# A change to a kernel

A Trainium2 kernel in Tile for eight cores. Each change is traced through the code before it is run; then its result is given, and at the end why.

## The inputs

From the reference program:

~~~python
kernel_name = 'mk_prb_d1_jaxref_r8_2837e1'
~~~

The reference program's inputs, by name, type and shape, before any split over the cores:

~~~text
L0_attn_hidden_states: bfloat16 [8, 512, 128]
L0_attn_Wq: bfloat16 [128, 128]
L0_attn_bq: bfloat16 [128]
L0_attn_Wk: bfloat16 [128, 128]
L0_attn_bk: bfloat16 [128]
L0_attn_Wv: bfloat16 [128, 128]
L0_attn_bv: bfloat16 [128]
L0_attn_Wo: bfloat16 [128, 128]
L0_attn_bo: bfloat16 [128]
L0_attn_Wpk: bfloat16 [128, 128]
L0_attn_bpk: bfloat16 [128]
L0_attn_Wpq: bfloat16 [128, 128]
L0_attn_bpq: bfloat16 [128]
L0_attn_rel_emb: bfloat16 [64, 128]
L0_attn_ln_g: bfloat16 [128]
L0_attn_ln_b: bfloat16 [128]
L0_ffn_router_w: bfloat16 [8, 128]
L0_ffn_w1_w: bfloat16 [8, 512, 128]
L0_ffn_w1_b: bfloat16 [8, 512]
L0_ffn_w2_w: bfloat16 [8, 128, 512]
L0_ffn_w2_b: bfloat16 [8, 128]
L0_ffn_wg_w: bfloat16 [8, 512, 128]
L0_ffn_wg_b: bfloat16 [8, 512]
~~~

## The kernel

This version passes the check below.

~~~python
import ml_dtypes
import numpy as np
import concourse.bass as bass
from concourse import mybir
BF = mybir.dt.bfloat16
F32 = mybir.dt.float32
ACTF = mybir.ActivationFunctionType
ALU = mybir.AluOpType
AX = mybir.AxisListType
NH, HD, S, H = 16, 8, 512, 128
E, F = 8, 512
SCALE = float(1.0 / np.sqrt(np.float32(24.0)))
BUCKET_POS = [32, 33, 34, 35, 36, 37, 38, 39, 40, 41, 42, 43, 44, 45, 46, 47, 48, 49, 50, 50, 51, 51, 52, 52, 53, 53,
              54, 54, 55, 55, 55, 56, 56, 56, 57, 57, 57, 58, 58, 58, 59, 59, 59, 59, 60, 60, 60, 60, 61, 61, 61, 61,
              61, 62, 62, 62, 62, 62]
BUCKET_NEG = [32, 31, 30, 29, 28, 27, 26, 25, 24, 23, 22, 21, 20, 19, 18, 17, 16, 15, 14, 14, 13, 13, 12, 12, 11, 11,
              10, 10, 9, 9, 9, 8, 8, 8, 7, 7, 7, 6, 6, 6, 5, 5, 5, 5, 4, 4, 4, 4, 3, 3, 3, 3, 3, 2, 2, 2, 2, 2, 1, 1,
              1, 1, 1, 1]
def bucket(delta):
    if delta >= 0:
        return BUCKET_POS[delta] if delta < len(BUCKET_POS) else 63
    return BUCKET_NEG[-delta] if -delta < len(BUCKET_NEG) else 0
UZ = 383
UY = 191
WZ = 368
WY = 176
GROUPS = [(0, 0), (0, 1), (1, 0), (1, 1)]
def make_consts():
    p = np.arange(128)
    h, d = p % 16, p // 16
    parts = {}
    parts["ident"] = np.eye(128)
    oh1 = np.zeros((128, UZ))
    for u in range(UZ):
        oh1[bucket(191 - u), u] = 1
    oh2 = np.zeros((128, UY))
    for u in range(UY):
        oh2[bucket(u - 95), u] = 1
    parts["oh1"] = oh1
    parts["oh2"] = oh2
    perm = np.zeros((128, 128))
    for i in range(128):
        perm[(i % 16) * 8 + i // 16, i] = 1
    parts["perm"] = perm
    n1 = 256 + UZ + UY
    for t in range(2):
        sb_, ra, rb = [], [], []
        for rot in range(2):
            sel = np.zeros((128, 128))
            r8 = np.zeros((128, 128))
            m63 = np.zeros((128, 128))
            m0 = np.zeros((128, 128))
            for i in range(128):
                if h[i] // 8 == t:
                    base = ((h[i] % 8) * 16 + 32 * rot) % 128
                    sel[i, base + d[i]] = 1
                    r8[i, base + 8] = 1
                    m63[i, base + 9: base + 12] = 1
                    m0[i, base + 12: base + 15] = 1
            sb_.append(sel)
            ra.append((r8, m63))
            rb.append((r8, m0))
        parts["S%d" % t] = np.concatenate([sb_[0], sb_[0], sb_[1], sb_[1]], 1)
        parts["A%d" % t] = np.concatenate([0 * sb_[0], ra[0][1], ra[1][1], ra[1][0]], 1)
        parts["B%d" % t] = np.concatenate([rb[0][0], rb[0][1], rb[1][1]], 1)
    row = p % 16
    mm = np.zeros((128, 128))
    ind = np.zeros((128, 256))
    k = np.arange(128)
    x = np.arange(256) - 64
    for i in range(128):
        r = row[i]
        if r < 8:
            mm[i] = 1
        elif 9 <= r <= 11:
            s = r - 9
            mm[i] = (k // 32 == s)
            ind[i] = (x >= 32 * s + 96)
        elif 12 <= r <= 14:
            s = r - 11
            mm[i] = (k // 32 == s)
            ind[i] = (x < 32 * s - 64)
    parts["mmid"] = mm
    parts["ind"] = ind
    parts["dmask"] = (15 - p[:, None] // 8 == np.arange(16)[None, :]).astype(np.float64)
    off = {}
    cur = 0
    cols = []
    for n, a in parts.items():
        off[n] = (cur, a.shape[1])
        cur += a.shape[1]
        cols.append(a)
    cb = np.concatenate(cols, 1).astype(ml_dtypes.bfloat16)
    cf = np.zeros((128, 3), np.float32)
    for par in range(2):
        cf[:, par] = ((p // 16) % 2 == par)
    cf[:, 2] = (row == 8)
    return cb, off, cf, n1
def make_buckets():
    q = np.arange(512).reshape(4, 128).T[:, :, None]
    d = q - np.arange(512)[None, None, :]
    tab = np.array([bucket(x) for x in range(-511, 512)])
    a = np.concatenate([tab[d + 511].reshape(128, 2048), np.tile(np.arange(64), (128, 1))], 1)
    return a.astype(ml_dtypes.bfloat16)
Z_MIN, Z_MAX = 1e-20, 1e33
def input_shard_spec():
    return {"L0_attn_hidden_states": (("core_a", "core_b", "hbm"), None, None)}
def ppos(c, q):
    if c == 0:
        return q + 64
    if c == 1:
        return q if q < 64 else (q + 704 if q < 320 else q + 256)
    if c == 2:
        return q + 1792 if q < 192 else (q + 1344 if q < 448 else q + 2048)
    return q + 1984
PIECES = [(0, 0, 512), (1, 0, 64), (1, 64, 320), (1, 320, 512), (2, 0, 192), (2, 192, 448), (2, 448, 512),
          (3, 0, 512)]
def kernel(tc, ins, outs):
    nc = tc.nc
    cbn, off, cfn, n1 = make_consts()
    cb_d = nc.inline_tensor(cbn, name="const_bf")
    cf_d = nc.inline_tensor(cfn, name="const_f32")
    ix_d = nc.inline_tensor(make_buckets(), name="const_buckets")
    g = {k.replace("L0_", ""): v for k, v in ins.items()}
    out = outs[0]
    with tc.sbuf_pool(name="sb", bufs=1) as sb, \
            tc.sbuf_pool(name="wk", bufs=3) as wk, \
            tc.sbuf_pool(name="pp", bufs=10) as pp, \
            tc.sbuf_pool(name="w2p", bufs=2) as w2p, \
            tc.sbuf_pool(name="wp", bufs=6) as wp, \
            tc.sbuf_pool(name="yp", bufs=2) as yp, \
            tc.sbuf_pool(name="zp", bufs=10) as zp, \
            tc.psum_pool(name="pu", bufs=4) as pu, \
            tc.tile_pool(name="dr", bufs=1, space=bass.MemoryType.DRAM) as dr, \
            tc.manual_schedule():
        def T(shape, dt, name):
            return sb.tile(shape, dt, name=name, tag=name)
        def unit():
            return pu.tile([128, 2, 512], F32, name="unit", tag="unit")
        def bank(dt=F32, n=512):
            return pu.tile([128, 2 * n], dt, name="unit", tag="unit")[:, 0:n]
        rel = T([64, 128], BF, "rel")
        xt = T([128, 4, 128], BF, "xt")
        cb = T([128, cbn.shape[1]], BF, "cb")
        cf = T([128, 3], F32, "cf")
        lng = T([64, 128], BF, "lng")
        lnb = T([64, 128], BF, "lnb")
        W = {n: T([128, 128], BF, n) for n in ["Wq", "Wk", "Wpk", "Wpq", "Wv", "Wo"]}
        cols = T([128, 4], BF, "cols")
        rows = T([1, 3, 128], BF, "rows")
        rwn = T([8, 128], BF, "rwn")
        b2 = T([8, 128], BF, "b2")
        bn_ = T([32, 2, 128], BF, "bn")
        nc.sync.dma_start(out=xt[:], in_=g["attn_hidden_states"][0].rearrange("(p c) d -> p c d", p=128))
        nc.scalar.dma_start(out=rel[:], in_=g["attn_rel_emb"][:, :])
        nc.sync.dma_start(out=cb[:, 0:n1], in_=cb_d[:, 0:n1])
        nc.scalar.dma_start(out=W["Wk"][:], in_=g["attn_Wk"][:, :])
        nc.gpsimd.dma_start(out=rwn[:], in_=g["ffn_router_w"][:, :])
        nc.gpsimd.dma_start(out=bn_[:, 0, :], in_=g["ffn_wg_b"].rearrange("e (c p) -> (e c) p", p=128))
        nc.gpsimd.dma_start(out=bn_[:, 1, :], in_=g["ffn_w1_b"].rearrange("e (c p) -> (e c) p", p=128))
        nc.scalar.dma_start(out=W["Wq"][:], in_=g["attn_Wq"][:, :])
        nc.scalar.dma_start(out=lng[:], in_=g["attn_ln_g"][None, :].to_broadcast([64, 128]))
        nc.scalar.dma_start(out=lnb[:], in_=g["attn_ln_b"][None, :].to_broadcast([64, 128]))
        nc.scalar.dma_start(out=W["Wpk"][:], in_=g["attn_Wpk"][:, :])
        nc.scalar.dma_start(out=W["Wpq"][:], in_=g["attn_Wpq"][:, :])
        ones = T([1, 512], BF, "ones")
        nc.vector.memset(ones[:], 1.0)
        onesq = T([128, 128], BF, "onesq")
        nc.vector.memset(onesq[:], 1.0)
        epsc = T([128, 8], F32, "epsc")
        nc.vector.memset(epsc[:], -0.5)
        warm = T([1, 1], F32, "warm")
        nc.scalar.activation(warm[:], epsc[0:1, 0:1], ACTF.Gelu)
        wT = {}
        def load_expert(e):
            for n in ("wg", "w1"):
                wT[n, e] = wp.tile([128, 1, 512], BF, name=n, tag=n)
                nc.sync.dma_start_transpose(wT[n, e][:], g["ffn_%s_w" % n][e])
            wT["w2", e] = wp.tile([128, 4, 128], BF, name="w2", tag="w2")
            nc.sync.dma_start_transpose(wT["w2", e][:], g["ffn_w2_w"][e])
        def C(n, rows_=128):
            o, w = off[n]
            return cb[0:rows_, o:o + w]
        rst = T([64, 6], F32, "rst")
        rmv = T([64, 2], F32, "rmv")
        st = T([128, 4, 6], F32, "st")
        mv = T([128, 4, 2], F32, "mv")
        rve = T([64, 1], F32, "rve")
        ve = T([128, 4], F32, "ve")
        rrs = T([64, 1], F32, "rrs")
        rs = T([128, 4], F32, "rs")
        for c in range(4):
            nc.vector.bn_stats(st[:, c, :], xt[:, c, :])
        for c in range(4):
            nc.vector.bn_aggr(mv[:, c, :], st[:, c, :])
        nc.vector.tensor_scalar(ve[:], mv[:, :, 1], 1e-5, None, op0=ALU.add)
        nc.gpsimd.tensor_tensor(out=rs[:], in0=ve[:], in1=epsc[:, 0:4], op=ALU.pow)
        nc.vector.bn_stats(rst[:], rel[:])
        nc.vector.bn_aggr(rmv[:], rst[:])
        nc.vector.tensor_scalar(rve[:], rmv[:, 1:2], 1e-5, None, op0=ALU.add)
        nc.gpsimd.tensor_tensor(out=rrs[:], in0=rve[:], in1=epsc[0:64, 0:1], op=ALU.pow)
        nc.gpsimd.dma_start(out=cols[:, 0:1], in_=g["attn_bq"][:, None])
        nc.gpsimd.dma_start(out=cols[:, 1:2], in_=g["attn_bk"][:, None])
        nc.gpsimd.dma_start(out=rows[:, 0, :], in_=g["attn_bpk"][None, :])
        nc.gpsimd.dma_start(out=rows[:, 1, :], in_=g["attn_bpq"][None, :])
        V1 = T([128, 4, 16, 32], BF, "V1")
        NBK = 4
        BKs = [T([128, 32 * 32 + 16], BF, "BK%d" % i) for i in range(NBK)]
        load_expert(0)
        nc.sync.dma_start(out=cb[:, n1:], in_=cb_d[:, n1:])
        load_expert(1)
        load_expert(2)
        nc.sync.dma_start(out=b2[:], in_=g["ffn_w2_b"][:, :])
        nc.sync.dma_start(out=cf[:], in_=cf_d[:, :])
        nc.sync.dma_start(out=W["Wv"][:], in_=g["attn_Wv"][:, :])
        nc.sync.dma_start(out=W["Wo"][:], in_=g["attn_Wo"][:, :])
        nc.sync.dma_start(out=cols[:, 2:3], in_=g["attn_bv"][:, None])
        nc.sync.dma_start(out=rows[:, 2, :], in_=g["attn_bo"][None, :])
        Wp = {}
        for n in ("Wk", "Wq"):
            Wp[n] = T([128, 128], BF, n + "p")
            nc.scalar.copy(Wp[n][:].rearrange("c (d h) -> c h d", d=8), W[n][:].rearrange("c (h d) -> c h d", d=8))
        xn = T([128, 4, 128], BF, "xn")
        for c in range(4):
            nc.vector.tensor_scalar(xn[:, c, :], xt[:, c, :], mv[:, c, 0:1], rs[:, c:c + 1],
                                    op0=ALU.subtract, op1=ALU.mult)
        pT2 = bank(BF, 1024)
        for c in range(4):
            nc.tensor.transpose(pT2[:, 128 * c:128 * c + 128], xt[:, c, :], C("ident"))
        nc.tensor.transpose(pT2[:, 512:520], rwn[:], C("ident", 8)[:, 0:8])
        nc.tensor.transpose(pT2[:, 520:552], bn_[:, 0, :], C("ident", 32)[:, 0:32])
        nc.tensor.transpose(pT2[:, 552:584], bn_[:, 1, :], C("ident", 32)[:, 0:32])
        pT = bank(BF, 1024)
        for c in range(4):
            nc.tensor.transpose(pT[:, 128 * c:128 * c + 128], xn[:, c, :], C("ident"))
        xnT = T([128, 512], BF, "xnT")
        xnN = T([128, 512], BF, "xnN")
        xnP = xnN[:].rearrange("p (a r) -> p r a", r=16)
        nc.vector.tensor_copy(xnT[:], pT[:, 0:512])
        xTr = T([128, 584], BF, "xTr")
        nc.scalar.copy(xTr[:], pT2[:, 0:584])
        nc.vector.tensor_copy(xnN[:].rearrange("q (p c) -> q p c", c=4),
                              pT[:, 0:512].rearrange("q (c p) -> q p c", c=4))
        re0 = T([64, 128], F32, "re0")
        nc.vector.tensor_scalar(re0[:], rel[:], rmv[:, 0:1], rrs[:, 0:1], op0=ALU.subtract, op1=ALU.mult)
        nc.vector.tensor_tensor(out=re0[:], in0=re0[:], in1=lng[:], op=ALU.mult)
        reb = T([64, 128], BF, "reb")
        nc.vector.tensor_tensor(out=reb[:], in0=re0[:], in1=lnb[:], op=ALU.add)
        rwT = xTr[:, 512:520]
        bgf = T([128, 64], F32, "bgf")
        nc.vector.tensor_copy(bgf[:], xTr[:, 520:584])
        lgt = T([128, 4, 8], F32, "lgt")
        mx = T([128, 4, 8], F32, "mx")
        ex = T([128, 4, 8], F32, "ex")
        gt = T([128, 4, 8], F32, "gt")
        gtb = T([128, 4, 8], BF, "gtb")
        pl = bank()
        for c in range(4):
            nc.tensor.matmul(pl[:, 8 * c:8 * c + 8], lhsT=xTr[:, 128 * c:128 * c + 128], rhs=rwT, start=True, stop=True)
        nc.tensor.matmul(pl[:, 32:40], lhsT=onesq[:], rhs=rwT, start=True, stop=True)
        lg = T([128, 5, 8], F32, "lg")
        nc.vector.tensor_copy(lg[:], pl[:, 0:40].rearrange("p (c e) -> p c e", c=5))
        mrs = T([128, 4], F32, "mrs")
        nc.vector.tensor_tensor(out=mrs[:], in0=mv[:, :, 0], in1=rs[:], op=ALU.mult)
        lg2 = T([128, 2, 4, 8], F32, "lg2")
        nc.vector.tensor_tensor(out=lg2[:, 0], in0=lg[:, 0:4, :], in1=rs[:, :, None].to_broadcast([128, 4, 8]),
                                op=ALU.mult)
        nc.vector.tensor_tensor(out=lg2[:, 1], in0=lg[:, 4:5, :].to_broadcast([128, 4, 8]),
                                in1=mrs[:, :, None].to_broadcast([128, 4, 8]), op=ALU.mult)
        nc.vector.tensor_tensor(out=lgt[:], in0=lg2[:, 0], in1=lg2[:, 1], op=ALU.subtract)
        for c in range(4):
            nc.vector.max(mx[:, c, :], lgt[:, c, :])
        nc.vector.tensor_tensor(out=ex[:], in0=lgt[:], in1=mx[:, :, 0:1].to_broadcast([128, 4, 8]), op=ALU.subtract)
        nc.scalar.activation(ex[:], ex[:], ACTF.Tanh, scale=0.5)
        nc.gpsimd.memset(V1[:], 1.0)
        for b in BKs:
            nc.gpsimd.memset(b[:], 0.0)
        def gates():
            sm = T([128, 4], F32, "sm")
            den = T([128, 4, 8], F32, "den")
            nc.vector.tensor_scalar(den[:], ex[:], -1.0, 1.0, op0=ALU.mult, op1=ALU.add)
            nc.vector.reciprocal(den[:], den[:])
            nc.vector.scalar_tensor_tensor(out=ex[:], in0=ex[:], scalar=1.0, in1=den[:], op0=ALU.add, op1=ALU.mult)
            nc.vector.reduce_sum(sm[:], ex[:], axis=AX.X)
            nc.vector.reciprocal(sm[:], sm[:])
            mk = T([128, 4, 8], F32, "mk")
            nc.vector.tensor_tensor(out=mk[:], in0=lgt[:], in1=mx[:, :, 1:2].to_broadcast([128, 4, 8]), op=ALU.is_ge)
            nc.vector.tensor_tensor(out=gt[:], in0=ex[:], in1=mk[:], op=ALU.mult)
            nc.vector.tensor_tensor(out=gt[:], in0=gt[:], in1=sm[:, :, None].to_broadcast([128, 4, 8]), op=ALU.mult)
            nc.vector.tensor_copy(gtb[:], gt[:])
        pE = T([128, UZ + UY], BF, "pE")
        pkE = pE[:, 0:UZ]
        pqE = pE[:, UZ:UZ + UY]
        p_d = dr.tile([128, UZ + UY], BF, name="p_d", tag="p_d")
        pcol = T([128, 2], F32, "pcol")
        reT = T([128, 64], BF, "reT")
        pos = T([64, 256], BF, "pos")
        def pos1():
            pr = bank(BF, 1024)
            nc.tensor.transpose(pr[:, 0:64], reb[:], C("ident", 64)[:, 0:64])
            yield
            nc.scalar.copy(reT[:], pr[:, 0:64])
        def pos2():
            ppo = bank()
            for i, n in enumerate(["Wpk", "Wpq"]):
                o = ppo[0:64, 128 * i:128 * i + 128]
                nc.tensor.matmul(o, lhsT=reT[:], rhs=W[n][:], start=True, stop=False)
                nc.tensor.matmul(o, lhsT=ones[:, 0:64], rhs=rows[:, i, :], start=False, stop=True)
            yield
            nc.scalar.copy(pos[:].rearrange("p (i d h) -> p i h d", i=2, d=8),
                           ppo[0:64, 0:256].rearrange("p (i h d) -> p i h d", i=2, d=8))
        def pos3():
            pe = unit()
            nc.tensor.matmul(pe[:, 0, 0:UZ], lhsT=pos[:, 0:128], rhs=C("oh1", 64), start=True, stop=True)
            nc.tensor.matmul(pe[:, 1, 0:UY], lhsT=pos[:, 128:256], rhs=C("oh2", 64), start=True, stop=True)
            yield
            nc.scalar.copy(pkE, pe[:, 0, 0:UZ])
            nc.scalar.copy(pqE, pe[:, 1, 0:UY])
            nc.sync.dma_start(out=p_d[:, :], in_=pE[:])
            nc.vector.tensor_copy(pcol[:, 0:1], pqE[:, UY - 1:UY])
            nc.vector.tensor_copy(pcol[:, 1:2], pqE[:, 0:1])
        colf = T([128, 4], F32, "colf")
        kp = T([128, 512], BF, "kp")
        qp = T([128, 512], BF, "qp")
        q_d = dr.tile([16, 128, 32], BF, name="q_d", tag="q_d")
        k_d = dr.tile([16, 128, 32], BF, name="k_d", tag="k_d")
        BQc = T([128, 16, 32], BF, "BQc")
        BKc = T([128, 16, 32], BF, "BKc")
        def kq1():
            pcl = bank()
            nc.tensor.matmul(pcl[:, 0:2], lhsT=C("perm"), rhs=cols[:, 0:2], start=True, stop=True)
            pqk = unit()
            nc.tensor.matmul(pqk[:, 1, :], lhsT=Wp["Wk"][:], rhs=xnP, start=True, stop=True)
            nc.tensor.matmul(pqk[:, 0, :], lhsT=Wp["Wq"][:], rhs=xnP, start=True, stop=True)
            yield
            nc.scalar.copy(colf[:, 0:2], pcl[:, 0:2])
            nc.scalar.activation(kp[:], pqk[:, 1, :], ACTF.Identity, bias=colf[:, 1:2])
            nc.scalar.activation(qp[:], pqk[:, 0, :], ACTF.Identity, bias=colf[:, 0:1])
            for d, a in ((k_d, kp), (q_d, qp)):
                nc.sync.dma_start(out=bass.AP(d[:, :, :].tensor, 15 * 4096, [[32, 128], [-4096, 16], [1, 32]]),
                                  in_=a[:].rearrange("p (r a) -> p r a", r=16))
        def fetch_qk():
            for dst, d in ((BKc, k_d), (BQc, q_d)):
                nc.sync.dma_start(out=dst[:].rearrange("p h a -> p (h a)"),
                                  in_=d[:, :, :].rearrange("r (d h) a -> (r d) (h a)", d=8))
        Z, ZZ = {}, {}
        def fetch(gi, j, eng):
            t, par = GROUPS[gi]
            h = 8 * t + par + 2 * j
            z = zp.tile([128, UZ + WY], BF, name="Z", tag="Z")
            eng.dma_start(out=z[:], in_=bass.AP(p_d[:, :].tensor, h * (UZ + UY),
                                                [[1, 16], [16 * (UZ + UY), 8], [1, UZ + WY]]))
            Z[gi, j] = z
            ZZ[gi, j] = z[:, UZ:UZ + WY]
        QB, QM, KA = {}, {}, {}
        qn = qp[:].rearrange("p (r a) -> p a r", r=16)
        kn = kp[:].rearrange("p (r a) -> p a r", r=16)
        KB, EX, EV = {}, {}, {}
        def drain(t, o, i, b):
            if t == 0:
                nc.scalar.activation(o, i, ACTF.Identity, bias=b)
            else:
                nc.vector.tensor_scalar(o, i, b, None, op0=ALU.add)
        def prepA(t):
            pc = bank()
            for rot in range(2):
                s = C("S%d" % t)[:, 256 * rot:256 * rot + 128]
                nc.tensor.matmul(pc[:, 2 * rot:2 * rot + 1], lhsT=s, rhs=pkE[:, 0:1], start=True, stop=True)
                nc.tensor.matmul(pc[:, 2 * rot + 1:2 * rot + 2], lhsT=s, rhs=pkE[:, UZ - 1:UZ], start=True, stop=True)
            yield
            KB[t] = T([128, 4], F32, "kb%d" % t)
            nc.vector.tensor_copy(KB[t][:], pc[:, 0:4])
        def prepX(t):
            e_ = T([128, 512], BF, "ex%d" % t)
            nc.vector.scalar_tensor_tensor(out=e_[:], in0=C("A%d" % t), scalar=pcol[:, 0:1], in1=C("S%d" % t),
                                           op0=ALU.mult, op1=ALU.add)
            nc.vector.scalar_tensor_tensor(out=e_[:, 0:384], in0=C("B%d" % t), scalar=pcol[:, 1:2],
                                           in1=e_[:, 0:384], op0=ALU.mult, op1=ALU.add)
            for i, v in enumerate(("up", "mid0", "mid1", "low")):
                EX[t, v] = e_[:, 128 * i:128 * i + 128]
        def prepB(t):
            ku = unit()
            nc.tensor.matmul(ku[:, 0, :], lhsT=C("S%d" % t)[:, 0:128], rhs=qn, start=True, stop=True)
            nc.tensor.matmul(ku[:, 1, :], lhsT=C("S%d" % t)[:, 384:512], rhs=qn, start=True, stop=True)
            yield
            for rot in range(2):
                qb = T([128, 640], BF, "QB%d%d" % (t, rot))
                nc.gpsimd.memset(qb[:, 0:64], 0.0)
                nc.gpsimd.memset(qb[:, 576:640], 0.0)
                drain(t, qb[:, 64:576], ku[:, rot, :], cf[:, 2:3])
                QB[t, rot] = qb
                qm = T([128, 2, 256], BF, "QM%d%d" % (t, rot))
                win = qb[:, 256 * rot:256 * rot + 256]
                win = bass.AP(win.tensor, win.offset, [list(win.ap[0]), [128, 2], [1, 256]])
                nc.gpsimd.tensor_tensor(out=qm[:], in0=win, in1=C("ind")[:, None, :].to_broadcast([128, 2, 256]),
                                        op=ALU.add)
                QM[t, rot] = qm
        def prepC(t):
            kl = unit()
            nc.tensor.matmul(kl[:, 0, :], lhsT=EX[t, "low"], rhs=kn, start=True, stop=True)
            nc.tensor.matmul(kl[:, 1, :], lhsT=EX[t, "up"], rhs=kn, start=True, stop=True)
            yield
            for i, v in enumerate(("low", "up")):
                EV[t, v] = T([128, 512], BF, "ka%s%d" % (v, t))
                b = KB[t][:, 2:3] if v == "low" else KB[t][:, 1:2]
                drain(t, EV[t, v][:], kl[:, i, :], b)
        def prepD(t):
            km = unit()
            nc.tensor.matmul(km[:, 0, :], lhsT=EX[t, "mid0"], rhs=kn, start=True, stop=True)
            nc.tensor.matmul(km[:, 1, :], lhsT=EX[t, "mid1"], rhs=kn, start=True, stop=True)
            yield
            for rot in range(2):
                e_ = T([128, 512], BF, "kam%d%d" % (t, rot))
                nc.vector.tensor_tensor(out=e_[:].rearrange("p (c k) -> p c k", c=4),
                                        in0=km[:, rot, :].rearrange("p (c k) -> p c k", c=4),
                                        in1=C("mmid")[:, None, :].to_broadcast([128, 4, 128]), op=ALU.mult)
                EV[t, "mid%d" % rot] = e_
        def prepE(t, par, vs=("low", "up", "mid0", "mid1")):
            for v in vs:
                kk = T([128, 512], BF, "KA%s%d%d" % (v, t, par))
                nc.gpsimd.tensor_scalar(kk[:], EV[t, v][:], cf[:, par:par + 1], 1.0, op0=ALU.mult, op1=ALU.mult)
                KA[v, t, par] = kk
        def values():
            pv_ = bank()
            for c in range(4):
                nc.tensor.matmul(pv_[:, 128 * c:128 * c + 128], lhsT=xnN[:, 128 * c:128 * c + 128],
                                 rhs=W["Wv"][:], start=True, stop=True)
            yield
            nc.vector.tensor_copy(V1[:, :, :, 0:8], pv_[:].rearrange("p (c h d) -> p c h d", c=4, h=16))
        def far_base(gi, j, un):
            t, par = GROUPS[gi]
            def mm(o, c, v, rot, q0, q1, start):
                b = (32 * j + 32 * rot) % 128
                nc.tensor.matmul(o, lhsT=KA[v, t, par][b:b + 32, 128 * c:128 * c + 128],
                                 rhs=QB[t, rot][b:b + 32, 64 + q0:64 + q1], start=start, stop=True,
                                 skip_group_check=True, tile_position=(b, 0))
            return [lambda: mm(un[:, 0, 0:320], 0, "low", 1, 192, 512, True),
                    lambda: mm(un[:, 1, 192:512], 3, "up", 0, 0, 320, True),
                    lambda: mm(un[:, 0, 320:512], 1, "low", 1, 320, 512, False),
                    lambda: mm(un[:, 1, 0:192], 2, "up", 0, 0, 192, False)]
        def expand(gi, j, n):
            hh = 8 * GROUPS[gi][0] + GROUPS[gi][1] + 2 * j
            BQ = wk.tile([128, 16, 32], BF, name="BQ", tag="BQ")
            nc.vector.tensor_tensor(out=BQ[:], in0=BQc[:, hh, None, :].to_broadcast([128, 16, 32]),
                                    in1=C("dmask")[:, :, None].to_broadcast([128, 16, 32]), op=ALU.mult)
            BK = BKs[n % NBK]
            nc.gpsimd.tensor_tensor(out=BK[:, 0:1024].rearrange("p (a x) -> p a x", a=32)[:, :, 16:32],
                                    in0=BKc[:, hh, :, None].to_broadcast([128, 32, 16]),
                                    in1=C("dmask")[:, None, :].to_broadcast([128, 32, 16]), op=ALU.mult)
            return BQ, BK
        def mid_base(gi, j, un):
            t, par = GROUPS[gi]
            g0 = 32 * j
            g1 = (32 * j + 32) % 128
            def mm(o, c, v, rot, rhs, start):
                b = g1 if rot else g0
                nc.tensor.matmul(o, lhsT=KA[v, t, par][b:b + 32, 128 * c:128 * c + 128], rhs=rhs, start=start,
                                 stop=False, skip_group_check=True, tile_position=(b, 0))
            qa = QM[t, 0][g0:g0 + 32]
            qb = QM[t, 1][g1:g1 + 32]
            ba = QB[t, 0][g0:g0 + 32]
            bb = QB[t, 1][g1:g1 + 32]
            return [lambda: mm(un[:, 0, 0:64], 1, "up", 0, ba[:, 64:128], True),
                    lambda: mm(un[:, 1, 448:512], 2, "low", 1, bb[:, 64 + 448:64 + 512], True),
                    lambda: mm(un[:, 0, 64:256], 0, "mid0", 0, qa[:, 0, 64:256], False),
                    lambda: mm(un[:, 1, 0:256], 2, "mid1", 1, qb[:, 0, :], False),
                    lambda: mm(un[:, 0, 256:512], 1, "mid0", 0, qa[:, 1, :], False),
                    lambda: mm(un[:, 1, 256:448], 3, "mid1", 1, qb[:, 1, 0:192], False)]
        def mid_c2p(gi, j, BQ, un):
            for o in range(-64, 192, 16):
                for b in range(2):
                    c0 = 1 if o < 0 and b == 0 else 2 * b
                    c1 = 3 if o >= 128 and b == 1 else 2 * b + 2
                    ov = un[:, b, :].rearrange("p (c x) -> p c x", c=2)[:, c0 - 2 * b:c1 - 2 * b, o + 64:o + 80]
                    a0 = 8 * c0 + o // 16
                    n = c1 - c0
                    rhs = BQ[:, :, a0:a0 + 8 * (n - 1) + 1:8].rearrange("p r c -> p c r")
                    nc.tensor.matmul(ov, lhsT=Z[gi, j][:, 176 - o:176 - o + 128], rhs=rhs, start=False, stop=False,
                                     skip_group_check=True)
        def mid_p2c(gi, j, BK, un):
            for c in range(4):
                for i in range(2):
                    for s in range(4):
                        lo, hi = 32 * s - 64, 32 * s + 96
                        lo = max(lo, 0) if c == 0 else lo
                        hi = min(hi, 128) if c == 3 else hi
                        a = 32 * (8 * c + 2 * s + i) + (16 if i == 0 else 0)
                        col = 256 * (c % 2) + lo + 64
                        y = lo - 32 * s - 16 * i + 80
                        nc.tensor.matmul(un[32 * s:32 * s + 32, c // 2, col:col + hi - lo], lhsT=BK[:, a:a + 32],
                                         rhs=ZZ[gi, j][:, y:y + hi - lo], start=False, stop=(i == 1),
                                         skip_group_check=True, tile_position=(0, 32 * s))
        def head_step(gi, j, ops_, Ps):
            j2 = (j + 2) % 4
            uf, um = unit(), unit()
            of, om = far_base(gi, j2, uf), mid_base(gi, j, um)
            for i in range(6):
                if i < 4:
                    of[i]()
                om[i]()
            yield
            p = Ps[j2][:]
            nc.scalar.activation(bass.AP(p.tensor, p.offset + 256, [list(p.ap[0]), [1536, 2], [1, 512]]), uf[:],
                                 ACTF.Exp, scale=SCALE)
            yield
            BQ, BK = ops_
            mid_c2p(gi, j, BQ, um)
            mid_p2c(gi, j, BK, um)
            p = Ps[j][:]
            nc.scalar.activation(bass.AP(p.tensor, p.offset, [list(p.ap[0]), [768, 4], [1, 256]]),
                                 um[:].rearrange("p b (c x) -> p (b c) x", c=2), ACTF.Exp, scale=SCALE)
        czs = {}
        def pv(gi, Pd):
            t, par = GROUPS[gi]
            pvb = bank()
            for c, q0, q1 in PIECES:
                for j in range(4):
                    h = 8 * t + par + 2 * j
                    a = ppos(c, q0)
                    nc.tensor.matmul(pvb[32 * j:32 * j + 32, q0:q1], lhsT=V1[:, c, h, :],
                                     rhs=Pd[j][:, a:a + q1 - q0], start=(c == 0), stop=(c == 3),
                                     skip_group_check=True, tile_position=(0, 32 * j))
            czs[gi] = T([128, 512], BF, "cz%d" % gi)
            nc.vector.tensor_copy(czs[gi][:], pvb)
        rall = T([128, 4, 4, 4], F32, "rall")
        ctxN = T([128, 4, 2, 4, 2, 8], BF, "ctxN")
        def norm(gi):
            t, par = GROUPS[gi]
            pt = bank(BF, 1024)
            for c in range(4):
                nc.tensor.transpose(pt[:, 128 * c:128 * c + 128], czs[gi][:].rearrange("p (x c) -> p c x", c=4)[:, c],
                                    C("ident"))
            v = pt[:, 0:512].rearrange("p (c j r) -> p c j r", c=4, j=4)
            nc.vector.reciprocal(rall[:, gi], v[:, :, :, 8])
            nc.vector.tensor_tensor(out=ctxN[:, :, t, :, par, :], in0=v[:, :, :, 0:8],
                                    in1=rall[:, gi, :, :, None].to_broadcast([128, 4, 4, 8]), op=ALU.mult)
        def zcheck():
            ok = T([128, 2, 64], F32, "ok")
            cnt = T([128, 1], F32, "cnt")
            cntb = T([128, 1], BF, "cntb")
            r = rall[:].rearrange("p g c j -> p (g c j)")
            nc.vector.tensor_scalar(ok[:, 0], r, 1.0 / Z_MAX, None, op0=ALU.is_ge)
            nc.vector.scalar_tensor_tensor(out=ok[:, 1], in0=r, scalar=1.0 / Z_MIN, in1=ok[:, 0],
                                           op0=ALU.is_le, op1=ALU.mult)
            nc.vector.reduce_sum(cnt[:], ok[:, 1], axis=AX.X)
            nc.vector.tensor_copy(cntb[:], cnt[:])
            yield
            pc = bank()
            nc.tensor.matmul(pc[0:1, 0:1], lhsT=cntb[:], rhs=onesq[:, 0:1], start=True, stop=True)
            nc.vector.tensor_scalar(flag[:], pc[0:1, 0:1], 8191.5, None, op0=ALU.is_lt)
        flag = T([1, 1], mybir.dt.int32, "flag")
        def exact_attention(dst, src):
            def big(dt=BF):
                return pp.tile([128, 2560 if dt == BF else 1280], dt, name="P", tag="P")
            ix = big()
            nc.sync.dma_start(out=ix[:, 0:2112], in_=ix_d[:, :])
            idx = ix[:, 0:2048].rearrange("p (c k) -> p c k", c=4)
            Sc = [big(F32)[:, 0:1024].rearrange("p (c k) -> p c k", c=2) for _ in range(2)]
            tm = [big(F32)[:, 0:1024].rearrange("p (c k) -> p c k", c=2) for _ in range(2)]
            mask_ = big()
            mask = mask_[:, 0:2048].rearrange("p (c k) -> p c k", c=4)
            ramp = mask_[:, 2048:2176].bitcast(F32)
            nc.vector.tensor_copy(ramp, ix[:, 2048:2112])
            Pe = big()[:, 0:2048].rearrange("p (c k) -> p c k", c=4)
            PT = big()[:, 0:2048].rearrange("p (c q) -> p c q", c=4)
            sm = big()
            qh, kh, pkT, pqT = sm[0:8, 0:512], sm[0:8, 512:1024], sm[0:8, 1024:1088], sm[0:8, 1088:1152]
            ctx = sm[:, 1152:1664].rearrange("p (c d) -> p c d", c=4)
            ctxTf = sm[:, 1664:2176]
            fl = sm[:, 2176:2560].bitcast(F32)
            c2 = big(F32)[:, 0:256].rearrange("p (c b) -> p c b", c=4)
            mxr, nb, rzr = fl[:, 0:4], fl[:, 4:8], fl[:, 8:12]
            with tc.For_i(0, NH, 1) as h:
                u = unit()
                sel = C("ident")[:, bass.ds(h, 8, 16)]
                nc.tensor.matmul(u[0:8, 0, :], lhsT=sel, rhs=qn, start=True, stop=True)
                nc.tensor.matmul(u[0:8, 1, :], lhsT=sel, rhs=kn, start=True, stop=True)
                nc.vector.tensor_copy(sm[0:8, 0:1024], u[0:8].rearrange("p b n -> p (b n)"))
                u = bank()
                for i in range(2):
                    nc.tensor.matmul(u[0:8, 64 * i:64 * i + 64], lhsT=pos[:, bass.ds(h + 128 * i, 8, 16)],
                                     rhs=C("ident", 64)[:, 0:64], start=True, stop=True)
                nc.vector.tensor_copy(sm[0:8, 1024:1152], u[0:8, 0:128])
                u = bank()
                for c in range(4):
                    nc.tensor.matmul(u[:, 64 * c:64 * c + 64], lhsT=qh[:, 128 * c:128 * c + 128], rhs=pkT,
                                     start=True, stop=True)
                nc.vector.tensor_copy(c2, u[:, 0:256].rearrange("p (c b) -> p c b", c=4))
                for i in range(2):
                    nc.vector.memset(Sc[i], 0.0)
                with tc.For_i(0, 64, 1) as b:
                    u = bank()
                    nc.tensor.matmul(u, lhsT=pqT[:, bass.ds(b, 1)].to_broadcast([8, 128]), rhs=kh,
                                     start=True, stop=True)
                    nc.vector.tensor_scalar(mask, idx, ramp[:, bass.ds(b, 1)], None, op0=ALU.is_equal)
                    for c in range(4):
                        nc.vector.scalar_tensor_tensor(out=tm[c // 2][:, c % 2], in0=u, scalar=c2[:, c, bass.ds(b, 1)],
                                                       in1=mask[:, c], op0=ALU.add, op1=ALU.mult)
                    for i in range(2):
                        nc.vector.tensor_tensor(out=Sc[i], in0=Sc[i], in1=tm[i], op=ALU.add)
                for i in range(2):
                    u = unit()
                    for cc_ in range(2):
                        nc.tensor.matmul(u[:, cc_, :], lhsT=qh[:, 128 * (2 * i + cc_):128 * (2 * i + cc_) + 128],
                                         rhs=kh, start=True, stop=True)
                    nc.vector.tensor_tensor(out=Sc[i], in0=Sc[i], in1=u[:], op=ALU.add)
                    nc.vector.reduce_max(mxr[:, 2 * i:2 * i + 2], Sc[i], axis=AX.X)
                nc.vector.tensor_scalar(nb, mxr, -SCALE, None, op0=ALU.mult)
                for c in range(4):
                    nc.scalar.activation(Pe[:, c], Sc[c // 2][:, c % 2], ACTF.Exp, scale=SCALE, bias=nb[:, c:c + 1])
                for kc in range(4):
                    u = bank(BF, 1024)
                    for c in range(4):
                        nc.tensor.transpose(u[:, 128 * c:128 * c + 128], Pe[:, c, 128 * kc:128 * kc + 128], C("ident"))
                    nc.vector.tensor_copy(PT[:, kc], u[:, 0:512])
                u = bank()
                for c in range(4):
                    for kc in range(4):
                        vh = V1[:, kc].rearrange("p h d -> p (h d)")[:, bass.ds(h * 32, 16)]
                        nc.tensor.matmul(u[:, 16 * c:16 * c + 16], lhsT=PT[:, kc, 128 * c:128 * c + 128], rhs=vh,
                                         start=(kc == 0), stop=(kc == 3), skip_group_check=True)
                uv = u[:, 0:64].rearrange("p (c d) -> p c d", c=4)
                nc.vector.reciprocal(rzr, uv[:, :, 8])
                nc.vector.tensor_tensor(out=ctx[:, :, bass.ds(h * 8, 8)], in0=uv[:, :, 0:8],
                                        in1=rzr[:, :, None].to_broadcast([128, 4, 8]), op=ALU.mult)
            u = bank(BF, 1024)
            for c in range(4):
                nc.tensor.transpose(u[:, 128 * c:128 * c + 128], ctx[:, c], C("ident"))
            nc.vector.tensor_copy(ctxTf, u[:, 0:512])
            u = bank()
            for c in range(4):
                o = u[:, 128 * c:128 * c + 128]
                nc.tensor.matmul(o, lhsT=ones[:, 0:128], rhs=brow[:], start=True, stop=False, skip_group_check=True)
                nc.tensor.matmul(o, lhsT=ctxTf.rearrange("p (x c) -> p c x", c=4)[:, c], rhs=W["Wo"][:],
                                 start=False, stop=True, skip_group_check=True)
            nc.vector.tensor_tensor(out=dst[:], in0=u.rearrange("p (c d) -> p c d", c=4), in1=src[:], op=ALU.add)
        acc = T([128, 4, 128], F32, "acc")
        att = T([128, 4, 128], F32, "att")
        ON_POOL = ()
        ON_ACT = (2,)
        def ffn_in(e, fc, hT):
            u = unit()
            nc.tensor.matmul(u[:, 0, :], lhsT=wT["wg", e][:, 0, 128 * fc:128 * fc + 128], rhs=xnT[:],
                             start=True, stop=True)
            nc.tensor.matmul(u[:, 1, :], lhsT=wT["w1", e][:, 0, 128 * fc:128 * fc + 128], rhs=xnT[:],
                             start=True, stop=True)
            yield
            y = wk.tile([128, 512], BF, name="y", tag="y")
            i = 4 * e + fc
            nc.scalar.activation(y[:], u[:, 0, :], ACTF.Gelu, bias=bgf[:, i:i + 1])
            if (e, fc) in ON_POOL:
                z = wk.tile([128, 512], BF, name="z", tag="z")
                nc.scalar.activation(z[:], u[:, 1, :], ACTF.Identity, bias=bgf[:, 32 + i:33 + i])
                nc.gpsimd.tensor_tensor(out=hT[:, fc, :], in0=z[:], in1=y[:], op=ALU.mult)
                return
            nc.vector.scalar_tensor_tensor(out=hT[:, fc, :], in0=u[:, 1, :], scalar=bgf[:, 32 + i:33 + i], in1=y[:],
                                           op0=ALU.add, op1=ALU.mult)
        def ffn_out(e, hT, last=None):
            u = bank()
            for c in range(4):
                for fc in range(4):
                    nc.tensor.matmul(u[:, 128 * c:128 * c + 128], lhsT=hT[:, fc, 128 * c:128 * c + 128],
                                     rhs=wT["w2", e][:, fc, :], start=(fc == 0), stop=(fc == 3),
                                     skip_group_check=True)
            yield
            if e in ON_ACT:
                ys = yp.tile([128, 4, 128], F32, name="ys", tag="ys")
                for c in range(4):
                    nc.scalar.activation(ys[:, c, :], u[:, 128 * c:128 * c + 128], ACTF.Copy, scale=gt[:, c, e:e + 1])
                nc.gpsimd.tensor_tensor(out=acc[:], in0=acc[:], in1=ys[:], op=ALU.add)
                return
            for c in range(4):
                nc.vector.scalar_tensor_tensor(out=last[c // 2][:, c % 2, :] if last else acc[:, c, :],
                                               in0=u[:, 128 * c:128 * c + 128], scalar=gt[:, c, e:e + 1],
                                               in1=(att if last else acc)[:, c, :], op0=ALU.mult, op1=ALU.add)
        def run(gen):
            for _ in gen:
                pass
        lag = []
        def step(gen):
            next(gen, None)
            if lag:
                run(lag.pop())
            lag.append(gen)
        def flush():
            while lag:
                run(lag.pop())
        def new_h():
            return w2p.tile([128, 4, 512], BF, name="hT", tag="hT")
        gT = T([8, 512], BF, "gT")
        def acc0a():
            pgt = bank(BF, 1024)
            for c in range(4):
                nc.tensor.transpose(pgt[0:8, 128 * c:128 * c + 128], gtb[:, c, :], C("ident"))
            yield
            nc.scalar.copy(gT[:], pgt[0:8, 0:512])
        def acc0b():
            pb2 = bank()
            for c in range(4):
                nc.tensor.matmul(pb2[:, 128 * c:128 * c + 128], lhsT=gT[:, 128 * c:128 * c + 128], rhs=b2[:],
                                 start=True, stop=True)
            yield
            nc.scalar.copy(acc[:], pb2.rearrange("p (c d) -> p c d", c=4))
            nc.gpsimd.tensor_tensor(out=acc[:], in0=acc[:], in1=xt[:], op=ALU.add)
        brow = T([1, 128], BF, "brow")
        ctxT = T([128, 512], BF, "ctxT")
        def outproj0():
            pb = bank()
            nc.tensor.matmul(pb[0:1, 0:128], lhsT=cols[:, 2:3], rhs=W["Wo"][:], start=True, stop=False)
            nc.tensor.matmul(pb[0:1, 0:128], lhsT=ones[:, 0:1], rhs=rows[:, 2, :], start=False, stop=True)
            yield
            nc.vector.tensor_copy(brow[:], pb[0:1, 0:128])
        def outproj1():
            pt = bank(BF, 1024)
            for c in range(4):
                nc.tensor.transpose(pt[:, 128 * c:128 * c + 128],
                                    ctxN[:, c].rearrange("p t j r d -> p (t j r d)"), C("ident"))
            yield
            nc.scalar.copy(ctxT[:], pt[:, 0:512])
        def outproj():
            po = bank()
            for c in range(4):
                o = po[:, 128 * c:128 * c + 128]
                nc.tensor.matmul(o, lhsT=ones[:, 0:128], rhs=brow[:], start=True, stop=False, skip_group_check=True)
                nc.tensor.matmul(o, lhsT=ctxT[:, 128 * c:128 * c + 128], rhs=W["Wo"][:], start=False, stop=True,
                                 skip_group_check=True)
            yield
            nc.vector.tensor_tensor(out=att[:], in0=po.rearrange("p (c d) -> p c d", c=4), in1=acc[:], op=ALU.add)
        def zfetch(gi):
            for j in range(4):
                fetch(gi, j, nc.sync)
        E_PRE = 6
        def plain(*fs):
            def gen():
                for f in fs:
                    f()
                return
                yield
            return gen
        side = {
            0: [pos1, kq1, plain(gates), pos2],
            1: [acc0a, acc0b, pos3, plain(lambda: prepX(0))],
            2: [lambda: prepA(0), None, lambda: prepB(0), lambda: prepC(0)],
            3: [None, lambda: prepD(0), None, None],
            4: [plain(lambda: prepE(0, 0)), None, None, None],
            5: [plain(lambda: expands(0)), None, None, None],
        }
        late = {0: [plain(lambda: prepE(0, 1, ("low", "up"))), values, plain(lambda: prepX(1))],
                1: [plain(lambda: prepE(0, 1, ("mid0", "mid1"))), lambda: prepA(1)],
                2: [lambda: prepB(1)],
                3: [lambda: prepC(1)],
                4: [lambda: prepD(1)],
                5: [plain(lambda: prepE(1, 0, ("low", "up")))],
                6: [plain(lambda: prepE(1, 0, ("mid0", "mid1")))],
                8: [plain(lambda: prepE(1, 1, ("low", "up"))), outproj0],
                9: [plain(lambda: prepE(1, 1, ("mid0", "mid1")))]}
        loads = {0: [lambda: load_expert(3), lambda: load_expert(4)],
                 1: [fetch_qk, lambda: load_expert(5), lambda: zfetch(0), lambda: zfetch(1)],
                 2: [], 3: [], 4: [], 5: []}
        heads = [(gi, j) for gi in range(4) for j in range(4)]
        exq, Pt = {}, {}
        def expands(n):
            exq[n] = expand(*heads[n], n)
        DEFER = 2
        held = []
        pend = None
        for e in range(E_PRE):
            hT = new_h()
            for fc in range(4):
                step(ffn_in(e, fc, hT))
                if fc == 2 and pend and e < E_PRE - DEFER + 1:
                    step(ffn_out(*pend))
                    pend = None
                f = side[e][fc]
                if f:
                    step(f())
            for f in loads[e]:
                f()
            if pend:
                held.append(pend)
            pend = (e, hT)
        load_expert(6)
        load_expert(7)
        Pt[0] = [pp.tile([128, 2560], BF, name="P", tag="P") for _ in range(4)]
        first = head_step(0, 0, exq[0], Pt[0])
        next(first)
        flush()
        next(first)
        held.append(pend)
        for i, hd in enumerate(held):
            late[i + 1].append(lambda hd=hd: ffn_out(*hd))
        for n, (gi, j) in enumerate(heads):
            if j == 0 and gi:
                Pt[gi] = [pp.tile([128, 2560], BF, name="P", tag="P") for _ in range(4)]
            if n + 1 < 16:
                expands(n + 1)
            run(head_step(gi, j, exq.pop(n), Pt[gi]) if n else first)
            for f in late.get(n, []):
                run(f())
            if gi >= 1 and j == 0:
                pv(gi - 1, Pt[gi - 1])
                if gi < 3:
                    zfetch(gi + 1)
            if gi >= 1 and j == 2:
                norm(gi - 1)
        mine = [T([128, 2, 128], BF, "mine%d" % i) for i in range(2)]
        every = [pp.tile([128, 2560], BF, name="P", tag="P")[:, 0:2048].rearrange("p (b f) -> p b f", b=8)
                 for i in range(2)]
        h6 = new_h()
        g0 = ffn_in(6, 0, h6)
        next(g0)
        pv(3, Pt[3])
        run(g0)
        step(ffn_in(6, 1, h6))
        step(ffn_in(6, 2, h6))
        norm(3)
        step(ffn_in(6, 3, h6))
        h7 = new_h()
        step(ffn_in(7, 0, h7))
        step(outproj1())
        step(ffn_in(7, 1, h7))
        zc = zcheck()
        next(zc)
        step(ffn_in(7, 2, h7))
        step(ffn_out(6, h6))
        run(zc)
        step(ffn_in(7, 3, h7))
        bad = nc.values_load(flag[0:1, 0:1], min_val=0, max_val=1)
        step(outproj())
        flush()
        with tc.If(bad > 0, preferred_fallthrough_block=False):
            exact_attention(att, acc)
        run(ffn_out(7, h7, last=mine))
        ov = out.rearrange("b (p c) d -> p b (c d)", p=128)
        with tc.collective(replica_groups=[list(range(8))], shared_outs=every, sems=2) as cc:
            for i in range(2):
                cc.remote_dma_broadcast_einops(every[i], mine[i][:].rearrange("p c d -> p (c d)"),
                                               remote_sem=cc.sems[i], repeat="R p f -> S p R f")
            for i in range(2):
                cc.wait_inc(cc.sems[i], 16, acquire=[every[i]])
        for i in range(2):
            (nc.sync if i == 0 else nc.scalar).dma_start(out=ov[:, :, 256 * i:256 * i + 256], in_=every[i])
~~~

## The check

Each version is built for the chip and then run in the instruction-level simulator with its race detector on. The run must end, and the outputs must be finite and agree with the reference within bounds. A version can fail by a data race, a semaphore race, a deadlock, NaN or inf, wrong values, a read of memory that it has not written, or a refusal by the build. The simulator fills memory that was never written with NaN and refuses most reads of bytes that still belong to an earlier tile. Tile gives a tile its slot at its first write; tiles of one tag take their slots in the order in which the code first writes them, while other ready work may be reordered; a deadlock over slots is found when the kernel is built.

## Change 1, to the kernel above

~~~diff
--- before.py
+++ after.py
@@ -539,10 +539,9 @@
             cnt = T([128, 1], F32, "cnt")
             cntb = T([128, 1], BF, "cntb")
             r = rall[:].rearrange("p g c j -> p (g c j)")
-            nc.vector.tensor_scalar(ok[:, 0], r, 1.0 / Z_MAX, None, op0=ALU.is_ge)
-            nc.vector.scalar_tensor_tensor(out=ok[:, 1], in0=r, scalar=1.0 / Z_MIN, in1=ok[:, 0],
-                                           op0=ALU.is_le, op1=ALU.mult)
-            nc.vector.reduce_sum(cnt[:], ok[:, 1], axis=AX.X)
+            nc.vector.tensor_scalar(ok[:, 0], r, 1.0 / Z_MAX, 1.0 / Z_MIN, op0=ALU.max, op1=ALU.min)
+            nc.vector.scalar_tensor_tensor(out=ok[:, 1], in0=ok[:, 0], scalar=1.0, in1=r, op0=ALU.mult,
+                                           op1=ALU.is_equal, accum_out=cnt[:])
             nc.vector.tensor_copy(cntb[:], cnt[:])
             yield
             pc = bank()
@@ -637,7 +636,7 @@
         acc = T([128, 4, 128], F32, "acc")
         att = T([128, 4, 128], F32, "att")
         ON_POOL = ()
-        ON_ACT = (2,)
+        ON_ACT = (2, 6)
         def ffn_in(e, fc, hT):
             u = unit()
             nc.tensor.matmul(u[:, 0, :], lhsT=wT["wg", e][:, 0, 128 * fc:128 * fc + 128], rhs=xnT[:],
@@ -822,15 +821,19 @@
         zc = zcheck()
         next(zc)
         step(ffn_in(7, 2, h7))
+        step(ffn_in(7, 3, h7))
         step(ffn_out(6, h6))
         run(zc)
-        step(ffn_in(7, 3, h7))
+        go = outproj()
+        next(go)
         bad = nc.values_load(flag[0:1, 0:1], min_val=0, max_val=1)
-        step(outproj())
         flush()
+        out7 = ffn_out(7, h7, last=mine)
+        next(out7)
+        run(go)
         with tc.If(bad > 0, preferred_fallthrough_block=False):
             exact_attention(att, acc)
-        run(ffn_out(7, h7, last=mine))
+        run(out7)
         ov = out.rearrange("b (p c) d -> p b (c d)", p=128)
         with tc.collective(replica_groups=[list(range(8))], shared_outs=every, sems=2) as cc:
             for i in range(2):
~~~

### Trace

1. The diff, hunk by hunk.
   - `zcheck`: the two range tests and the `reduce_sum` become a clamp into `ok[:, 0]`, then a compare into `ok[:, 1]` with `accum_out=cnt[:]`. Buffers: `ok`, `cnt`, `rall`.
   - `ON_ACT = (2, 6)`: expert 6's output goes through a `ys` tile (pool `yp`, 2 slots), ScalarE and GpSimd.
   - Tail: `step(ffn_in(7, 3, h7))` moves before `step(ffn_out(6, h6))`. `outproj` starts before `values_load` and ends before the `If`. The matmuls of `ffn_out(7, ...)` are issued before the `If` and read after it. PSUM tag `unit`, 4 slots of two banks.

2. `zcheck`, operands. `r` is `[128, 64]` F32 in SBUF, and `ok[:, 0]` and `ok[:, 1]` are each `[128, 64]` F32. The clamp has two immediates, 1e-33 and 1e20, both normal fp32 values. The second instruction has two SBUF inputs, both starting at partition 0, so the different-quadrant hang in the Trainium skill's VectorE page does not arise. `cnt` is F32 `[128, 1]`, so the accumulation is not low precision.

3. `zcheck`, value. For r inside [1e-33, 1e20], max and then min return r unchanged, multiplying by 1.0 keeps it, and `is_equal` gives 1. Per partition the sum is 64, exact in the bf16 `cntb`. The matmul against `onesq` sums 128 × 64 = 8192, and `8191.5, None, op0=ALU.is_lt` gives 0. An r outside the range is moved by the clamp and yields 0, so the count falls to 8191 or less and the flag is 1.
   Could `accum_out` reduce by something other than addition? The Trainium skill does not say which reduction this instruction uses. A smaller count would set the flag, and the branch then runs `exact_attention(att, acc)`, which computes the same attention by another route. That would cost time and not correctness, provided the branch itself is sound (step 8).

4. Who writes `cnt` before `cntb` reads it? The accumulator output does, and the next line `nc.vector.tensor_copy(cntb[:], cnt[:])` reads it on the same engine. The VectorE page warns that a same-engine read after write still needs a semaphore. `cnt` is named as an output operand, so Tile sees the write and emits the wait. `rall[:, 3]` is written by `norm(3)`, which is called before `zc = zcheck()`.

5. `ON_ACT` with 6. `ffn_out(6, h6)` has `last=None`, so the early return skips nothing but the accumulation into `acc`. Each `nc.scalar.activation(ys[:, c, :], ..., ACTF.Copy, scale=gt[:, c, e:e + 1])` reads `u` in PSUM and writes an F32 SBUF tile. GpSimd then reads only `acc` and `ys`, both in SBUF, so its lack of PSUM access is respected. `ys` is the second tile of its tag and there are two slots. `gt[:, c, 6:7]` is filled by `gates`.

6. The new tail run by hand.
   - `step(ffn_in(7,2))` leaves it in `lag`.
   - `step(ffn_in(7,3))` issues its two matmuls, finishes (7,2), and holds (7,3).
   - `step(ffn_out(6,h6))` issues 16 matmuls into u6, then finishes (7,3). `h7` is now complete in all four `fc`. `lag` holds `ffn_out(6)`.
   - `run(zc)` takes `pc` and writes `flag`.
   - `next(go)` takes `po` and issues its matmuls. `ctxT` was drained when `step(ffn_in(7, 1, h7))` ran the lagging `outproj1`, and `brow` comes from `late[8]`.
   - `values_load` reads `flag`, already written.
   - `flush()` drains u6 into `ys` and `acc`.
   - `next(out7)` issues 16 matmuls into u7 from the complete `h7`.
   - `run(go)` writes `att = po + acc`, with expert 6 already in `acc`.
   Was `acc` short of expert 6 when `att` was formed? The flush stands before `run(go)`, and Tile orders VectorE's read after GpSimd's write.

7. Slots before the `If`: u(7,3), u6, pc and po take four slots. u7 needs one back. u(7,3) is drained by code issued before `pc`, and `pc` by the flag's comparison, so neither depends on u7. At `next(out7)` at most u6 and po remain besides u7. Could `values_load` close a cycle between queues? It needs the flag, which needs the `pc` matmul and the `cntb` copy, both earlier in code than every engine's load. No cycle.

8. u7 across the `If`. Its matmuls precede the branch, and its readers, the four `scalar_tensor_tensor` into `mine`, follow in `run(out7)`. Inside the branch `exact_attention` calls `unit()` or `bank()` repeatedly on the same tag. Does it need the slot of u7? Run its loop: `u = unit()` is drained by `tensor_copy(sm[0:8, 0:1024], ...)`, the next `bank()` by another copy, the `c2` bank by a copy, the inner loop's `u` by four VectorE reads, and so on; one tile is live at a time. Three slots are left, since po is released by `run(go)` before the branch.
   With strict rotation, the fourth tile taken in the branch would fall on u7's slot, whose release lies after the branch, and the build would find a deadlock. Tile's scheduler takes a slot from a free pool, though, so a held slot is passed over and the other three serve the branch. The printed lines do not show the allocator itself, so this is the main doubt.

9. PSUM contents and collisions. u7's two banks belong to no other live tile, so a `start=True` matmul in the branch cannot clear its written-bits or share its bank with a VectorE read. Within u7 the four column groups run in sequence, each finishing at `fc == 3` before the next starts, so a later clear harms no open group. The same holds in `po`, whose two-matmul groups are sequential.

10. `att` in the branch. `exact_attention` writes `dst[:]` from `u + src`, with `src = acc` including expert 6, so it replaces `att` with the same composition. `run(out7)` after the branch reads `att` and adds gated expert 7 once: `in1=(att if last else acc)[:, c, :]`. No expert is counted twice or lost. `mine` is written in full before the broadcast, which is untouched.

11. Weighing. Arithmetic, data order and operand rules hold. The riskiest new access is u7, written before the `If` and read after it while the branch allocates from the same tag; one live tile at a time in `exact_attention`, with a free pool of three slots, closes it. The residual risk is a slot deadlock at build, and a smaller one is the form of `accum_out`. The forecast is that the version passes.

Verdict before the run: it passes the check (chance of passing: 77 in 100).

### Result

The version deadlocked.

~~~text
concourse.bass_interp.DeadlockException: Deadlock detected!
Tile unit_2452 (needed by I-2427, BassTileConditionalBlock from kernel.py::834) is waiting for a slot of tag 'unit' (without tag= or offset=, a tile's tag is its name) of pool 'pu' (bufs=4); only 1 of that tag's slots is held (by unit_2409), but this control-flow block can't start until as many are free as its body uses.
If the tiles on a line above must be live at the same time, raise bufs= for their tag or give some of them another tag.
Core 0, ins I-2563, InstTensorScalarPtr from kernel.py::672 deadlocked waiting for instruction I-2562, InstTensorTensor from kernel.py::635 to complete in instruction I-2563
Core 0, ins I-2563, InstTensorScalarPtr from kernel.py::672 deadlocked waiting for instruction I-2427, BassTileConditionalBlock from kernel.py::834 to start in instruction I-2563
Core 0, ins I-2564, InstTensorScalarPtr from kernel.py::672 deadlocked waiting for instruction I-2562, InstTensorTensor from kernel.py::635 to complete in instruction I-2564
Core 0, ins I-2564, InstTensorScalarPtr from kernel.py::672 deadlocked waiting for instruction I-2563, InstTensorScalarPtr from kernel.py::672 to start in instruction I-2564
Core 0, ins I-2565, InstTensorScalarPtr from kernel.py::672 deadlocked waiting for instruction I-2564, InstTensorScalarPtr from kernel.py::672 to start in instruction I-2565
Core 0, ins I-2566, InstTenso
~~~

## Trying a fix

The message says conditional block I-2427 needs tile `unit_2452`, while `unit_2409` holds one slot of `unit`, and that the block starts only when as many slots are free as its body uses. Three of four are free, so the body is counted at four; `exact_attention` takes more than four `unit` or `bank` tiles in turn. The holder is likely u7, taken by the added `next(out7)`: u6 and po are drained before the `If`. Its readers, I-2563 to I-2565 at line 672, follow the block and wait for it and for I-2562, its last add. The list is cut there. Step 8 counted tiles live together, not the block's demand. While the body is counted at four, no other `unit` tile may cross the `If`. PSUM's eight banks are already used by four two-bank slots, so `run(out7)` must take u7 after the branch.

~~~diff
--- before.py
+++ after.py
@@ -830,5 +830,4 @@
         flush()
         out7 = ffn_out(7, h7, last=mine)
-        next(out7)
         run(go)
         with tc.If(bad > 0, preferred_fallthrough_block=False):
~~~

At the `If`, u(7,3), u6, pc and po have all been drained by earlier lines, so all four `unit` slots can come free. `run(out7)` then issues the matmuls and their reads together after the branch, as the passing kernel does. No tile or byte is added. The clamp with `accum_out`, expert 6 on ScalarE and the earlier `outproj` stay. The remaining risk is a fault in `accum_out` or the new order that the deadlock hid. Chance of passing: 86 in 100.

The patched version passed the check.

The pass confirms that nothing else in the change fails the check; the patched version was not run on a chip. The patch cures the fault but gives up expert 7's early matmuls. "Must take u7 after the branch" is too strong: u7 could also be copied to SBUF before it. Of I-2563 to I-2565, only I-2563 is printed waiting for both the block and I-2562.

## Why change 1 failed

Tile admits an `If` as one unit, and the message gives the rule: it can't start until as many slots of the tag `unit` are free as its body uses. Unrolled, with each `For_i` body counted once, `exact_attention` calls `unit()` or `bank()` thirteen times, eleven in the loop over heads and two after it. These tiles take turns on the four slots and use all of them, so three free slots were refused. The held tile is u7: the patch removes only `next(out7)`, and the build then passes. In the first kernel, `flush()` stood before the branch and `run(ffn_out(7, h7, last=mine))` after it, so no `unit` tile spanned it.

On a chip. The build stops while the instructions are being ordered, so no program exists and nothing reaches a chip.

The trace in hindsight. Step 8 went wrong. It found the right tile and the right branch, then closed on "a held slot is passed over and the other three serve the branch". That assumes tiles inside the branch get slots one by one, so it weighed peak liveness instead of the body's demand. Tile's rule that an `If` schedules everything inside "as a discrete unit" pointed the other way; the exact admission rule comes from the message.

Step 8's alternative, a rotation that reaches the held slot, is also not the reported mechanism. Step 11 repeats the false closure. Step 7 looked for a cycle only up to the branch.

Step 3's doubt about `accum_out` is no fault in this check: the patched version keeps that line, though the pass does not show which reduction it performs or that the flag stayed 0.

To carry over. When a change leaves a tile written before a Tile `If` and read after it, count the slots of that tag that the branch body uses as a whole. Its tiles may take turns on all `bufs` slots, as the thirteen do on four here, even if only one is live at a time. The slots that the body's tiles use plus those held across the branch by other tiles must fit `bufs`.
